# A change to a kernel

A Trainium2 kernel in raw Bass. Each change is traced through the code before it is run; then its result is given, and at the end why.

## The inputs

From the reference program:

~~~python
kernel_name = 'mk_adaln_d1_jaxref_r8_a32c88'
~~~

The reference program's inputs, by name, type and shape:

~~~text
L0_attn_hidden_states: float32 [4, 512, 512]
L0_attn_Wq: float32 [4096, 512]
L0_attn_Wkr: float32 [512, 512]
L0_attn_Wdk: float32 [512, 512]
L0_attn_Wupk: float32 [512, 512]
L0_attn_Wupv: float32 [1024, 512]
L0_attn_Wo: float32 [512, 4096]
L0_ffn_router_weight: float32 [64, 512]
L0_ffn_router_bias: float32 [64]
L0_ffn_expert_bias: float32 [64, 512]
L0_c: float32 [4, 512]
L0_wmod: float32 [512, 3072]
~~~

## The kernel

This version passes the check below. Parts that the changes do not touch are left out, as marked.

~~~python
from contextlib import ExitStack
import numpy as np
import concourse.bass as bass
from concourse import mybir
F32 = mybir.dt.float32
F32R = mybir.dt.float32r
ALU = mybir.AluOpType
ACT = mybir.ActivationFunctionType
P = 128
BATCH, SEQ, HID = 4, 512, 512
HEADS, KV, HD = 32, 8, 128
GROUP = HEADS // KV
LOW = 64
ROPE_HALF = 32
EXPERTS = 64
CH = HID // P
QT = SEQ // P
TILES = BATCH * QT
UNITS = KV * BATCH
ALL = UNITS * GROUP
# ... lines 21 to 24 left out
KVC = NOPE + HD
CAUSAL = P * QT * (QT + 1) // 2
# ... lines 27 to 33 left out
FIRST_CHUNKS = CHUNKS[4:]
# ... lines 35 to 48 stand in the diff
MOD_READ = [1, 2, 4, 7, 8, 10]
MOD_DONE = [1, 2, 6, 7, 8, 12]
def q_offset(qt):
    return P * qt * (qt + 1) // 2
def passes(a, b):
    return [(a[0], b[1]), (a[1], b[0]), (a[0], b[0])]
def place(u):
    return (u // SHARED, u % SHARED) if u < AGAIN else (u - AGAIN, BATCH - 1)
def last_unit(b):
    return AGAIN - SHARED + b if b < SHARED else UNITS - 1
# ... lines 59 to 74 left out
def build(nc, A, out):
    ctx = ExitStack()
    with ctx:
        F_RING, W_RING = 5, 4
        base = (nc.sbuf_base + 63) // 64 * 64
        class Region:
            def __init__(self, start):
                self.at = start
            def take(self, name, shape, dt=F32):
                t = nc.alloc_sbuf_tensor_at(name, shape, dt, offset=self.at)
                self.at += (4 * int(np.prod(shape[1:])) + 31) // 32 * 32
                return t
        whole = Region(base)
        ident = whole.take("ident", [P, P])
# ... lines 89 to 94 left out
        stage = [whole.take(f"stage{i}", [P, HID]) for i in range(2)]
        hi_start = whole.at
        lo_start = hi_start + 4 * BATCH * CH * SEQ
# ... lines 98 to 108 stand in the diff
        PT_hi = whole.take("PT_hi", [P, CAUSAL], F32R)
        PT = [PT_hi, whole.take("PT_lo", [P, CAUSAL], F32R)]
        PT_raw = whole.take("PT_raw", [P, CAUSAL])
        blocks = whole.take("blocks", [P, CAUSAL])
        blocks_v = blocks[:].rearrange("p (j s a) -> p s j a", j=SUBS, a=SUB)
        probs_at = whole.at
        probs = whole.take("probs", [P, CAUSAL])
# ... lines 116 to 146 left out
        gate1, shift2, scale2, gate2 = [], [], [], []
        for b in range(BATCH):
            under = Region(hi_start + b * hT_bytes)
            for tiles, n in ((gate1, "gate1"), (shift2, "shift2"), (scale2, "scale2"), (gate2, "gate2")):
                tiles.append(under.take(f"{n}_{b}", [P, HID]))
        x_in, h2T = stage[0], stage[1]
# ... lines 153 to 180 left out
        for j, at in enumerate((hi_start + 2 * hT_bytes, lo_start + 2 * hT_bytes,
                                hi_start + 3 * hT_bytes, lo_start + 3 * hT_bytes)):
            wmod.append(Region(at).take(f"wmod{j}", [P, CH, HID]))
        wmod += wmod[0:2]
        bank = {n: ctx.enter_context(nc.psum_tensor(f"bank_{n}", [P, 512], F32))
                for n in ("s3", "s2", "s1", "pv", "o0", "o1", "o2", "o3")}
# ... lines 187 to 190 left out
        vblocks_d = [nc.dram_tensor(f"vblocks{i}", [P, SEQ], F32).ap() for i in range(2)]
        v_raw = kv_raw[:].rearrange("p (i k a) -> p k i a", i=SUBS, a=SUB)
        v_parts = [[w[:].rearrange("p k (i a) -> p k i a", a=SUB) for w in ws] for ws in v]
        blocks_d = [nc.dram_tensor(f"blocks{i}", [P, CAUSAL], F32).ap() for i in range(2)]
        mod_d = nc.dram_tensor("mod_scratch", [4, BATCH, HID], F32).ap()
        wc_rows = wc_d.rearrange("g p c k -> (g p) (c k)")
        x_tiles = A["x"].rearrange("(b j p) n -> b p j n", p=P, j=QT)
        x_rows = A["x"].rearrange("(i p) n -> i p n", p=P)
        out_rows = out.rearrange("(i p) n -> i p n", p=P)
        wmod_v = A["wmod"].rearrange("(c p) (j n) -> j p c n", p=P, n=HID)
        LAST_UNIT = UNITS - 1
        def q_bank(t):
# ... lines 203 to 219 stand in the diff
            return ap.rearrange("p (i q a) -> p i q a", i=SUBS, a=SUB) if moved(t) else ap
        def queries_in_order(ap, t):
            return ap.rearrange("p (q i a) -> p i q a", i=SUBS, a=SUB) if moved(t) else ap
# ... lines 223 to 231 left out
        def sem(name):
            return ctx.enter_context(nc.semaphore(name))
# ... lines 234 to 240 left out
        d_ws = {n: sem(f"d_ws_{n}") for n in CHUNKS}
        d_wl = {n: sem(f"d_wl_{n}") for n in CHUNKS}
        d_tw = [sem(f"d_tw{i}") for i in range(2)]
# ... lines 244 to 250 stand in the diff
        act_pro, act_comb, act_h = sem("act_pro"), sem("act_comb"), sem("act_h")
        dve_pro, dve_mod, dve_ln, dve_xn, dve_h = (sem("dve_pro"), sem("dve_mod"), sem("dve_ln"), sem("dve_xn"),
                                                   sem("dve_h"))
# ... lines 254 to 257 left out
        pe_s, pe_qp, pe_pv = sem("pe_s"), sem("pe_qp"), sem("pe_pv")
        act_t, act_exp, act_norm, act_q, act_o = (sem("act_t"), sem("act_exp"), sem("act_norm"), sem("act_q"),
                                                  sem("act_o"))
        dve_s, dve_ri, dve_r, dve_o = (sem("dve_s"), sem("dve_ri"),
                                                      sem("dve_r"), sem("dve_o"))
        pool_a, pool_q = sem("pool_a"), sem("pool_q")
        pe_t, act_e, dve_e = sem("pe_t"), sem("act_e"), sem("dve_e")
        pe_v, pe_k, pe_op = sem("pe_v"), sem("pe_k"), sem("pe_op")
        act_v, act_k = sem("act_v"), sem("act_k")
# ... lines 267 to 276 stand in the diff
        def score_read(t, qt):
            return QT * (t + 1) - qt
# ... lines 279 to 289 left out
        def again(t):
            found = []
            for u in range(AGAIN, UNITS):
                found += [(f"wq{h}", u) for h in range(GROUP) if t == GROUP * u + h - 6]
                found += [(f"wo{h}", u) for h in range(GROUP) if t == GROUP * (u - 1) + h + 3]
# ... lines 295 to 309 stand in the diff
                pe.wait_ge(dve_pro, SILU)
# ... lines 311 to 313 left out
                for c in range(CH):
                    mm = pe.matmul(ps[0:BATCH, :], c_silu[:, c, :], wmod[j][:, c, :], start=(c == 0), stop=(c == CH - 1))
# ... lines 316 to 346 left out
            def wait_weights(u, name):
                g, b = place(u)
                if u >= AGAIN:
                    pe.wait_ge(d_wl[name], 32 * (g + 1))
                elif b == 0:
                    i = CHUNKS.index(name)
                    pe.wait_ge(pool_w, chunk_event(g if i < 4 else g - 1, i) + 1)
# ... lines 354 to 386 left out
            def scores(t, tiles):
# ... lines 388 to 396 left out
                for qt in tiles:
# ... lines 398 to 401 left out
                    for n, (q, k) in enumerate(passes(qT[t % 2], kT)):
                        mm = pe.matmul(score_bank[qt], q[:, qt * P:(qt + 1) * P], k[:, 0:(qt + 1) * P],
                                       start=(n == 0), stop=(n == 2))
                    mm.then_inc(pe_s, 1)
            def transpose_part(t, n):
                name, keys = T_PARTS[n]
# ... lines 408 to 419 stand in the diff
                            pe.wait_ge(act_norm, 2 * t + 2)
                        o = KEY_OFFSET[kb] - start + (qt - kb) * P
                        mm = pe.transpose(bank[name][:, o:o + P], row(t, qt)[:, kb * P:(kb + 1) * P], ident[:])
                mm.then_inc(pe_t, 1)
            def values(t):
                u, h = t // GROUP, t % GROUP
# ... lines 426 to 444 stand in the diff
            def out_head(t):
                u, h = t // GROUP, t % GROUP
                pe.wait_ge(dve_o, t + 1)
                wait_weights(u, f"wo{h}")
                if t == 0:
                    pe.wait_ge(dve_vt, 1)
# ... lines 451 to 474 stand in the diff
                    for c in range(CH):
                        mm = pe.transpose(bank[ps][:, c * P:(c + 1) * P], h2[i % F_RING][:, c * P:(c + 1) * P],
                                          ident[:])
                    mm.then_inc(transposed, 1)
            def ffn_logits(i, ps):
                if 0 <= i < TILES:
                    pe.wait_ge(h2T_copy, i + 1)
                    pe.wait_ge(d_router, 48)
                    for c in range(CH):
                        mm = pe.matmul(bank[ps][:, 0:EXPERTS], h2T[:, c * P:(c + 1) * P], router[:, c, :],
                                       start=(c == 0), stop=(c == CH - 1))
                    mm.then_inc(logits_done, 1)
            def ffn_weights_T(i, ps):
                if 0 <= i < TILES:
                    pe.wait_ge(weighed, i + 1)
                    pe.transpose(bank[ps][0:EXPERTS, 0:P], weight[i % W_RING][:], ident[:]).then_inc(wT, 1)
            def ffn_mix(i, ps):
                if 0 <= i < TILES:
                    pe.wait_ge(wT_copy, i + 1)
                    pe.matmul(bank[ps][:], weightT[i % W_RING][:], experts[:], start=True, stop=True).then_inc(
                        mix_done, 1)
            def tile_waits(*pairs, last=TILES - 1):
                for s, i in pairs:
                    if i >= 0:
                        pe.wait_ge(s, min(i, last) + 1)
            def step(t):
                u, h, n, before = t // GROUP, t % GROUP, ffn_tile(t), ffn_tile(t - 1)
                if before is not None:
                    tile_waits((wT_copy, before - 3), (h2T_copy, before - 1), last=EARLY_TILES - 1)
                scores(t + 1, QUERY_ORDER)
                if t == 0:
                    pe.wait_ge(dve_h, BATCH * CH)
                q_proj(t + 3)
                if h == 0 and u + 1 < UNITS:
# ... lines 509 to 515 stand in the diff
                    ffn_mix(early(n - 4), "s1")
                    ffn_logits(early(n - 2), "s2")
                if t > 0:
                    values(t - 1)
                if n is not None:
                    tile_waits((mixed, n - 4), last=EARLY_TILES - 1)
# ... lines 522 to 541 stand in the diff
            transpose_modulation()
# ... lines 543 to 588 left out
            pe.wait_ge(act_comb, COMBINED)
# ... lines 590 to 626 stand in the diff
                for m in range(CH):
                    act.activation(wdk[0][:, m, :], wdk_in[:, m, :], ACT.Copy).then_inc(split_w, 1)
# ... lines 629 to 664 left out
            def q_split(t):
                act.wait_ge(pool_a, t + 1)
                if t >= 2:
                    act.wait_ge(pe_s, 4 * (t - 1))
                act.activation(qT[t % 2][0][:], rot_c[:], ACT.Copy).then_inc(act_q, 1)
# ... lines 670 to 679 left out
            def exponentials(t, half):
                m = t % 2
                for qt in HALVES[half]:
                    act.wait_ge(dve_s, score_read(t, qt))
                    ins = act.activation(row(t, qt), row(t, qt), ACT.Exp, bias=row_min[m][:, qt:qt + 1], scale=-1.0,
                                         accum_out=row_sum[m][:, qt:qt + 1])
                ins.then_inc(act_exp, 1)
            def normalise(t, half):
                act.wait_ge(dve_ri, 2 * t + half + 1)
# ... lines 689 to 700 stand in the diff
                    act.wait_ge(pe_pv, t)
                for half in range(2):
                    at = slice(half * CAUSAL // 2, (half + 1) * CAUSAL // 2)
# ... lines 704 to 710 stand in the diff
                    act.wait_ge(transposed, i + 1)
                    if i > 0:
                        act.wait_ge(logits_done, i)
                    act.activation(h2T[:], bank[ps][:], ACT.Copy).then_inc(h2T_copy, 1)
            def ffn_exp(i):
                if 0 <= i < TILES:
                    s, w = small[i % F_RING], i % W_RING
                    act.wait_ge(minus_max, i + 1)
                    act.activation(logit[w][:], logit[w][:], ACT.Exp, bias=s[:, 5:6], accum_out=s[:, 6:7]).then_inc(
                        exp_done, 1)
            def ffn_weights_copy(i, ps):
                if 0 <= i < TILES:
                    act.wait_ge(wT, i + 1)
                    if i >= W_RING:
                        act.wait_ge(mix_done, i - W_RING + 1)
# ... lines 726 to 732 stand in the diff
                if h == 0:
# ... lines 734 to 736 left out
                exponentials(t + 1, 0)
                if h == 2 and u + 1 < UNITS:
                    k_split(u + 1)
                exponentials(t + 1, 1)
                normalise(t + 1, 0)
                normalise(t + 1, 1)
# ... lines 743 to 767 stand in the diff
            act.activation(c_exp[:], c_in[:], ACT.Exp, scale=-1.0).then_inc(act_pro, 1)
# ... lines 769 to 821 left out
            q_split(2)
            act.wait_ge(pe_comb, COMBINED)
            for s in d_wc:
# ... lines 825 to 845 stand in the diff
# ... lines 846 to 927 left out
            def v_split_lo(u):
                dve.wait_ge(act_v, u + 1)
                hi, lo = v_parts[u % 2]
                dve.tensor_tensor(lo, v_raw, hi.bitcast(F32), ALU.subtract).then_inc(dve_v, 1)
            def mask_and_max(t, half):
# ... lines 933 to 940 stand in the diff
                        dve.memset(wait_slot[:, qt:qt + 1], 0.0)
                    dve.tensor_tensor_reduce(row(t, qt), score_bank[qt], mask[:, SEQ - (qt + 1) * P:], -SCALE,
                                             -LOWEST, ALU.add, ALU.min, row_min[m][:, qt:qt + 1]).then_inc(dve_s, 1)
            def invert_sums(t, half):
# ... lines 945 to 955 stand in the diff
                dve.wait_ge(act_norm, 2 * t + 1)
                for qt in QUERY_ORDER:
                    if qt == 1:
# ... lines 959 to 962 left out
                    if qt == 3:
                        dve.transpose(blocks_v[:, KEY_OFFSET[3] // P], keys[:, 3])
                ins.then_inc(dve_tp, 1)
# ... lines 966 to 993 stand in the diff
                    dve.wait_ge(x1, i + 1)
                    if i >= F_RING:
                        dve.wait_ge(mixed, i - F_RING + 1)
# ... lines 997 to 1021 left out
            def ffn_shift(i):
                if 0 <= i < TILES:
                    b, m = i // QT, i % F_RING
                    dve.wait_ge(root, i + 1)
                    dve.wait_ge(scaled, i + 1)
                    dve.scalar_tensor_tensor(out=h2[m][:], in0=h2[m][:], scalar=small[m][:, 3:4], in1=shift2[b][:],
                                             op0=ALU.mult, op1=ALU.add).then_inc(shifted, 1)
# ... lines 1029 to 1037 left out
            def ffn_minus_max(i):
                if 0 <= i < TILES:
                    s = small[i % F_RING]
                    dve.wait_ge(bias, i + 1)
                    dve.tensor_scalar(s[:, 5:6], s[:, 4:5], -1.0, None, ALU.mult).then_inc(minus_max, 1)
            def ffn_largest(i):
                if 0 <= i < TILES:
                    s, w = small[i % F_RING], i % W_RING
                    dve.wait_ge(exp_done, i + 1)
                    dve.reciprocal(s[:, 7:8], s[:, 6:7])
                    dve.max(top8[i % F_RING][:], logit[w][:]).then_inc(top_done, 1)
            def ffn_replace(i):
                if 0 <= i < TILES:
                    w = i % W_RING
                    dve.wait_ge(top_done, i + 1)
                    if i >= W_RING:
                        dve.wait_ge(weighed, i - W_RING + 1)
                    dve.match_replace(rest[w][:], top8[i % F_RING][:], logit[w][:], 0.0).then_inc(replaced, 1)
            def ffn_choose(i):
                if 0 <= i < TILES:
                    w = i % W_RING
                    dve.wait_ge(replaced, i + 1)
                    dve.tensor_tensor(rest[w][:], logit[w][:], rest[w][:], ALU.subtract).then_inc(chosen, 1)
# ... lines 1061 to 1068 left out
            def ffn_top(i):
                ffn_largest(i)
                ffn_replace(i)
                ffn_choose(i)
                ffn_weigh(i)
            def ffn_out(i, ps, whole=False):
                if 0 <= i < TILES:
# ... lines 1076 to 1080 left out
                    if whole:
                        dve.wait_ge(mixed, i + 1)
                        done = 2 * (i - (TILES - 2))
                        dve.tensor_tensor(h2[m][:], h2[m][:], gate2[b][:], ALU.mult).then_inc(dve_end, 1)
                        dve.wait_ge(dve_end, done + 1)
                        dve.tensor_tensor(h2[m][:], h2[m][:], y[:, i, :], ALU.add).then_inc(dve_end, 1)
# ... lines 1087 to 1098 stand in the diff
                invert_sums(t + 1, 0)
                q_rope(t + 3)
                invert_sums(t + 1, 1)
                if h == 0 and u + 1 < UNITS:
                    k_rope(u + 1)
                if h == 2 and u + 1 < UNITS:
                    transpose_values(u + 1)
                if n is not None:
                    ffn_top(early(n - 3))
                    ffn_bias(early(n - 2), "s2")
                    ffn_minus_max(early(n - 2))
# ... lines 1110 to 1137 stand in the diff
            dve.reciprocal(c_exp[:], c_exp[:]).then_inc(dve_pro, 1)
            dve.wait_ge(dve_pro, 2)
            dve.tensor_tensor(c_silu[:], c_in[:], c_exp[:], ALU.mult).then_inc(dve_pro, 1)
# ... lines 1141 to 1194 left out
            dve.wait_ge(act_comb, COMBINED)
# ... lines 1196 to 1241 stand in the diff
                pool.wait_ge(dve_ln, 2 * (b + 1))
                pool.wait_ge(dve_pro, POWER)
                pool.tensor_scalar(ve[:, s], mean_var[:, s, 1], EPS, None, ALU.add).then_inc(pool_ln, 1)
# ... lines 1245 to 1254 left out
            def q_rope(t):
                pool.wait_ge(dve_r, t + 1)
                pool.tensor_tensor(rot_c[:], rot_c[:], rot_s[:], ALU.add).then_inc(pool_a, 1)
            def q_split(t):
                hi, lo = qT[t % 2]
                pool.wait_ge(act_q, t + 1)
                pool.tensor_tensor(lo[:], rot_c[:], hi[:].bitcast(F32), ALU.subtract).then_inc(pool_q, 1)
# ... lines 1262 to 1278 left out
            def ffn_gate(i):
                b, j = i // QT, i % QT
                if 0 <= i < EARLY_TILES:
# ... lines 1282 to 1287 stand in the diff
                    pool.wait_ge(aggregated, i + 1)
                    pool.tensor_scalar(small[m][:, 2:3], small[m][:, 1:2], EPS, None, ALU.add).then_inc(with_eps, 1)
                    pool.wait_ge(with_eps, i + 1)
# ... lines 1291 to 1305 left out
            def step(t):
# ... lines 1307 to 1309 left out
                if n is not None:
                    ffn_norm(early(n - 1))
                if h == 2 and u + 1 < UNITS:
                    k_split(u + 1)
                q_rope(t + 3)
                q_split(t + 3)
                if h == 0 and u + 1 < UNITS:
                    k_rope(u + 1)
                for g, i in pieces(t):
                    split_piece(CHUNKS[i], i % 2, chunk_event(g, i))
# ... lines 1320 to 1362 left out
            clear_y(2)
# ... lines 1364 to 1375 stand in the diff
                    sp.wait_ge(pe_mod, j - 3)
# ... lines 1377 to 1439 left out
            def load_values(u):
                sp.wait_ge(d_vw[u % 2], 16 * (u // 2 + 1))
                rows = vblocks_d[u % 2].rearrange("(i b) (j x) -> j b i x", b=SUB, j=SUBS)
                for j in range(SUBS):
                    to = kv_raw[j * SUB:(j + 1) * SUB, :].rearrange("p (i x) -> p i x", i=SUBS)
                    sp.dma_start(to, rows[j]).then_inc(d_vr[u % 2], 16)
            def load_transposed(t):
# ... lines 1447 to 1449 left out
                rows = blocks_d[t % 2].rearrange("(i b) (j x) -> j b i x", b=SUB, j=SUBS)
# ... lines 1451 to 1461 stand in the diff
                        sp.wait_ge(pool_w, chunk_event(KV - 1, 3) + 1)
                        sp.wait_ge(pe_qp, GROUP * last_unit(0) + GROUP)
# ... lines 1464 to 1466 left out
                    if i > 0:
                        sp.wait_ge(x1, i)
# ... lines 1469 to 1474 stand in the diff
                        sp.wait_ge(out_done, i + 1)
# ... lines 1476 to 1518 left out
            for t in range(ALL):
# ... lines 1520 to 1535 left out
                if moved(t + 1):
                    store_blocks(t + 1)
# ... lines 1538 to 1553 stand in the diff
        sync_program(nc.sync)
# ... lines 1555 to 1600 left out
~~~

## The check

Each version is built for the chip and then run in the instruction-level simulator with its race detector on. The run must end, and the outputs must be finite and agree with the reference within bounds. A version can fail by a data race, a semaphore race, a deadlock, NaN or inf, wrong values, a read of memory that it has not written, or a refusal by the build. The simulator fills memory that was never written with NaN and refuses most reads of bytes that still belong to an earlier tile.

## Change 1, to the kernel above

~~~diff
--- before.py
+++ after.py
@@ -35,14 +35,13 @@
 FIRST = len(FIRST_CHUNKS)
 SUB = 32
 SUBS = P // SUB
-BY_PE = ALL - 3
-SOON = ALL - GROUP
+BY_PE = ALL - 1
 FFN_FROM = (AGAIN - SHARED + 1) * GROUP + 3
 FFN_EVERY = 2
 EARLY_TILES = SHARED * QT
 KEY_ORDER = [0, 1, 3, 2]
 KEY_OFFSET = {0: 0, 1: 512, 3: 896, 2: 1024}
-T_PARTS = [("o0", [0]), ("o1", [1, 3]), ("o0", [2])]
+T_PARTS = [("s3", [0]), ("s2", [1, 3]), ("s1", [2])]
 QUERY_ORDER = [3, 2, 1, 0]
 COMBINED = KV // 2 * CH
 COMBINE_BANKS = ["s3", "s2"] * (COMBINED // 2 - 1) + ["s3", "o1"]
@@ -98,11 +97,19 @@
         hT = [whole.take(f"hT_{p}", [P, BATCH * CH, SEQ], F32R) for p in ("hi", "lo")]
         wq_at = whole.at
         wq = [whole.take(f"wq_{p}", [P, GROUP, CH, HD], F32R) for p in ("hi", "lo")]
+        wk_at = whole.at
         wk = [whole.take(f"wk_{p}", [P, CH, HD], F32R) for p in ("hi", "lo")]
         wv = [whole.take(f"wv_{p}", [P, CH, HD], F32R) for p in ("hi", "lo")]
         wo_at = whole.at
-        OT_end = [Region(at).take(f"OT_end_{p}", [P, GROUP, SEQ], F32R)
-                  for at, p in ((wq_at, "hi"), (wq_at + 4 * GROUP * CH * HD, "lo"))]
+        PT_end, OT_end = [], []
+        for at, p in ((wq_at, "hi"), (wq_at + 4 * GROUP * CH * HD, "lo")):
+            under_wq = Region(at)
+            PT_end.append(under_wq.take(f"PT_end_{p}", [P, CAUSAL], F32R))
+            OT_end.append(under_wq.take(f"OT_end_{p}", [P, SEQ], F32R))
+            assert under_wq.at <= at + 4 * GROUP * CH * HD
+        under_wk = Region(wk_at)
+        x_end = [under_wk.take(f"x_end{j}", [P, HID]) for j in range(QT)]
+        assert under_wk.at <= wo_at
         wo = [whole.take(f"wo_{p}", [P, GROUP, HID], F32R) for p in ("hi", "lo")]
         shared = whole.at
         OT = [whole.take(f"OT_{p}", [P, SEQ], F32R) for p in ("hi", "lo")]
@@ -203,17 +210,12 @@
             return bank["pv" if t < 3 else "s3"]
         def kv_bank(u):
             return bank["o3" if u == 0 else "s2"]
-        def out_bank(u, j):
-            return bank[f"o{j}" if u < LAST_UNIT else ("pv", "o3")[j % 2]]
+        def pv_bank(t):
+            return bank["pv" if moved(t) else "s3"]
         def heads_out(t):
-            if t // GROUP == LAST_UNIT:
-                return [w[:, t % GROUP, :] for w in OT_end]
-            return [w[:] for w in OT]
-        def soon(t):
-            return t >= SOON and t % GROUP == 0
+            return [w[:] for w in (OT if moved(t) else OT_end)]
         def row(t, qt):
-            buf = blocks if t == BY_PE + 1 else probs
-            return buf[:, q_offset(qt):q_offset(qt + 1)]
+            return probs[:, q_offset(qt):q_offset(qt + 1)]
         def moved(t):
             return t < BY_PE
         def queries(ap, t):
@@ -244,7 +246,7 @@
         d_tr = [sem(f"d_tr{i}") for i in range(2)]
         d_vw = [sem(f"d_vw{i}") for i in range(2)]
         d_vr = [sem(f"d_vr{i}") for i in range(2)]
-        d_xin, d_router = sem("d_xin"), sem("d_router")
+        d_xin, d_xend, d_router = sem("d_xin"), sem("d_xend"), sem("d_router")
         d_rows = [sem(f"d_rows{b}") for b in range(BATCH)]
         d_out = [sem(f"d_out{i}") for i in range(F_RING)]
         pe_mod, pe_comb, pe_xt, pe_modT = sem("pe_mod"), sem("pe_comb"), sem("pe_xt"), sem("pe_modT")
@@ -267,10 +269,10 @@
         dve_vt, dve_v, dve_kr, dve_y = sem("dve_vt"), sem("dve_v"), sem("dve_kr"), sem("dve_y")
         pool_ka, pool_k = sem("pool_ka"), sem("pool_k")
         act_w, pool_w = sem("act_w"), sem("pool_w")
-        (gated, x1, stat, aggregated, with_eps, root, normed, scaled, shifted, transposed, h2T_copy, logits_done,
+        (gated, residual, x1, stat, aggregated, with_eps, root, normed, scaled, shifted, transposed, h2T_copy, logits_done,
          bias, minus_max, exp_done, top_done, replaced, chosen, weighed, wT, wT_copy, mix_done, mixed, gated2,
          out_done) = (sem(f"f_{n}") for n in (
-             "gated", "x1", "stat", "aggregated", "with_eps", "root", "normed", "scaled", "shifted", "transposed",
+             "gated", "residual", "x1", "stat", "aggregated", "with_eps", "root", "normed", "scaled", "shifted", "transposed",
              "h2T", "logits", "bias", "minus_max", "exp", "top", "replaced", "chosen", "weighed", "wT", "wT_copy",
              "mix", "mixed", "gated2", "out"))
         dve_end = sem("dve_end")
@@ -295,15 +297,11 @@
                 found += [("wk", u)] if t == GROUP * (u - 2) + 1 else []
                 found += [("wv", u)] if t == GROUP * (u - 2) + 3 else []
             return found
-        def part_event(t, n):
-            return 3 * (t - BY_PE) + n
         def ffn_tile(t):
             n, rest = divmod(t - FFN_FROM, FFN_EVERY)
             return n if rest == 0 and 0 <= n < EARLY_TILES + 4 else None
         def early(i):
             return i if i < EARLY_TILES else -1
-        def at_end(i):
-            return i if i >= EARLY_TILES else -1
         def tensor_program(pe):
             def modulation(j):
                 ps = bank["o0" if j % 2 == 0 else "o1"]
@@ -408,12 +406,6 @@
                 start = KEY_OFFSET[keys[0]]
                 if n == 0:
                     pe.wait_ge(act_norm, 2 * t + 1)
-                    if t == BY_PE:
-                        pe.wait_ge(dve_y, QT * LAST_UNIT - 1)
-                    else:
-                        pe.wait_ge(dve_e, part_event(t, 0))
-                if n == 2:
-                    pe.wait_ge(dve_e, part_event(t, 1))
                 for kb in keys:
                     for qt in reversed(range(kb, QT)):
                         if n == 0 and qt == 1:
@@ -426,19 +418,19 @@
                 if moved(t):
                     pe.wait_ge(pool_t, 2 * t + 2)
                 else:
-                    pe.wait_ge(dve_e, part_event(t, 3))
+                    pe.wait_ge(dve_e, len(T_PARTS))
                 if h == 0:
                     pe.wait_ge(dve_v, u + 1)
-                if t > 0:
+                if t > 0 and moved(t):
                     pe.wait_ge(dve_o, t)
                 for kb in KEY_ORDER:
                     at, size = KEY_OFFSET[kb], (QT - kb) * P
-                    for n, (a, p) in enumerate(passes(v[u % 2], PT)):
+                    for n, (a, p) in enumerate(passes(v[u % 2], PT if moved(t) else PT_end)):
                         if moved(t):
                             to = bank["pv"][:].rearrange("p (i k) -> p i k", i=SUBS)[:, :, kb * SUB:P]
                             ps = p[:].rearrange("p (i k) -> p i k", i=SUBS)[:, :, at // SUBS:(at + size) // SUBS]
                         else:
-                            to, ps = bank["pv"][:, kb * P:SEQ], p[:, at:at + size]
+                            to, ps = pv_bank(t)[:, kb * P:SEQ], p[:, at:at + size]
                         mm = pe.matmul(to, a[:, kb, :], ps,
                                        start=(kb == 0 and n == 0), stop=(kb == KEY_ORDER[-1] and n == 2))
                 mm.then_inc(pe_pv, 1)
@@ -451,24 +443,11 @@
                 for j in range(QT):
                     if h == 0 and u > 0:
                         pe.wait_ge(dve_y, QT * (u - 1) + j + 2)
-                    for n, (o, w) in enumerate(passes(OT, wo)):
-                        mm = pe.matmul(out_bank(u, j)[:], o[:, j * P:(j + 1) * P], w[:, h, :],
+                    for n, (o, w) in enumerate(passes(heads_out(t), wo)):
+                        mm = pe.matmul(bank[f"o{j}"][:], o[:, j * P:(j + 1) * P], w[:, h, :],
                                        start=(h == 0 and n == 0), stop=(h == GROUP - 1 and n == 2))
                     if h == GROUP - 1:
                         mm.then_inc(pe_op, 1)
-            def out_last(j):
-                ps = out_bank(LAST_UNIT, j)
-                pe.wait_ge(dve_o, ALL)
-                if j >= 2:
-                    pe.wait_ge(dve_y, QT * LAST_UNIT + j)
-                pe.matmul(ps[:], ident[:], y[:, TILES - QT + j, :], start=True, stop=False)
-                for h in range(GROUP):
-                    if j == 0:
-                        wait_weights(LAST_UNIT, f"wo{h}")
-                    for n, (o, w) in enumerate(passes(OT_end, wo)):
-                        mm = pe.matmul(ps[:], o[:, h, j * P:(j + 1) * P], w[:, h, :],
-                                       start=False, stop=(h == GROUP - 1 and n == 2))
-                mm.then_inc(pe_op, 1)
             def ffn_transpose(i, ps):
                 if 0 <= i < TILES:
                     pe.wait_ge(shifted, i + 1)
@@ -509,7 +488,7 @@
                     k_proj(u + 1)
                 if h == 2 and u + 1 < UNITS:
                     v_proj(u + 1)
-                if t >= 2 and not soon(t - 1):
+                if t >= 2 and t < ALL - 2:
                     out_head(t - 2)
                 if n is not None:
                     pe.wait_ge(dve_s, score_read(t + 1, 0))
@@ -522,20 +501,8 @@
                     ffn_transpose(early(n - 1), "s1")
                     tile_waits((bias, n - 2), last=EARLY_TILES - 1)
                     ffn_weights_T(early(n - 3), "s2")
-                if soon(t):
-                    out_head(t - 1)
-            def last_step(t):
-                transpose_part(t, 0)
-                transpose_part(t, 1)
-                if t == BY_PE:
-                    values(t - 1)
-                if t + 1 < ALL:
-                    scores(t + 1, QUERY_ORDER[:2])
-                    transpose_part(t, 2)
-                    scores(t + 1, QUERY_ORDER[2:])
-                else:
-                    transpose_part(t, 2)
-                values(t)
+                if t == ALL - 2:
+                    out_head(t - 2)
             modulation(0)
             modulation(1)
             combine(0)
@@ -590,37 +557,41 @@
             pe.wait_ge(pool_h, BATCH * CH)
             for t in range(BY_PE):
                 step(t)
-            for t in range(BY_PE, ALL):
-                last_step(t)
-            for n in range(TILES - GROUP - 1, TILES):
-                j = n - (TILES - GROUP - 1)
-                if n == TILES - GROUP - 1:
-                    pe.wait_ge(dve_s, score_read(ALL - 1, 0))
-                tile_waits((bias, n - 3))
-                ffn_logits(at_end(n - 2), "s2")
-                tile_waits((mixed, n - 5))
-                ffn_mix(at_end(n - 4), "s3")
-                tile_waits((h2T_copy, n - 2))
-                ffn_transpose(at_end(n - 1), "o2")
-                tile_waits((wT_copy, n - 4))
-                ffn_weights_T(at_end(n - 3), "s1")
-                if j < QT:
-                    out_last(j)
-            a, b, c, d = range(TILES - QT, TILES)
-            pe.wait_ge(dve_y, QT * LAST_UNIT + QT)
-            ffn_mix(a, "pv")
+            out_head(ALL - 3)
+            for n in range(len(T_PARTS)):
+                transpose_part(BY_PE, n)
+            values(ALL - 2)
+            values(ALL - 1)
+            out_head(ALL - 2)
+            out_head(ALL - 1)
+            a, b, c, d = range(EARLY_TILES, TILES)
+            ffn_transpose(a, "pv")
+            ffn_logits(a, "s2")
+            tile_waits((h2T_copy, a))
+            ffn_transpose(b, "pv")
+            tile_waits((bias, a))
+            ffn_logits(b, "s2")
+            tile_waits((h2T_copy, b))
+            ffn_transpose(c, "pv")
+            ffn_weights_T(a, "s1")
             tile_waits((bias, b))
             ffn_logits(c, "s2")
-            ffn_transpose(d, "o0")
+            pe.wait_ge(dve_y, QT * UNITS - 3 + 1)
+            ffn_mix(a, "o0")
+            tile_waits((h2T_copy, c))
+            ffn_transpose(d, "pv")
             tile_waits((wT_copy, a))
             ffn_weights_T(b, "s1")
-            ffn_logits(d, "o1")
-            tile_waits((mixed, a - 1))
-            ffn_mix(b, "s3")
-            ffn_weights_T(c, "o3")
+            tile_waits((bias, c))
+            ffn_logits(d, "s2")
+            pe.wait_ge(dve_y, QT * UNITS + 1)
+            ffn_mix(b, "o1")
+            tile_waits((wT_copy, b))
+            ffn_weights_T(c, "s1")
             ffn_mix(c, "o2")
-            ffn_weights_T(d, "s2")
-            ffn_mix(d, "o0")
+            tile_waits((wT_copy, c))
+            ffn_weights_T(d, "s1")
+            ffn_mix(d, "o3")
         def scalar_program(act):
             def split_down():
                 act.wait_ge(d_wdk, 16)
@@ -689,12 +660,10 @@
                 for qt in HALVES[half]:
                     ins = act.activation(row(t, qt), row(t, qt), ACT.Copy, scale=row_inv[t % 2][:, qt:qt + 1])
                 ins.then_inc(act_norm, 1)
-            def split_part_hi(t, n):
+            def split_part_hi(n):
                 at, size = part_range(n)
-                if t == BY_PE:
-                    act.wait_ge(pe_pv, BY_PE)
-                act.wait_ge(pe_t, part_event(t, n + 1))
-                act.activation(PT[0][:, at:at + size], bank[T_PARTS[n][0]][:, 0:size], ACT.Copy).then_inc(act_e, 1)
+                act.wait_ge(pe_t, n + 1)
+                act.activation(PT_end[0][:, at:at + size], bank[T_PARTS[n][0]][:, 0:size], ACT.Copy).then_inc(act_e, 1)
             def split_moved_hi(t):
                 act.wait_ge(d_tr[t % 2], 16 * SUBS * (t // 2 + 1))
                 if t > 0:
@@ -704,7 +673,7 @@
                     act.activation(PT[0][:, at], PT_raw[:, at], ACT.Copy).then_inc(act_t, 1)
             def o_split_hi(t):
                 act.wait_ge(pe_pv, t + 1)
-                act.activation(queries_in_order(heads_out(t)[0], t), queries(bank["pv"][:], t),
+                act.activation(queries_in_order(heads_out(t)[0], t), queries(pv_bank(t)[:], t),
                                ACT.Copy).then_inc(act_o, 1)
             def ffn_h2T(i, ps):
                 if 0 <= i < TILES:
@@ -726,7 +695,7 @@
                     act.activation(weightT[i % W_RING][:], bank[ps][0:EXPERTS, 0:P], ACT.Copy).then_inc(wT_copy, 1)
             def step(t):
                 u, h, n = t // GROUP, t % GROUP, ffn_tile(t)
-                if t >= 2 and not soon(t - 1):
+                if t >= 2:
                     o_split_hi(t - 2)
                 if t > 0:
                     split_moved_hi(t - 1)
@@ -743,25 +712,9 @@
                 q_split(t + 3)
                 for g, i in pieces(t):
                     split_chunk(g, i)
-                if soon(t):
-                    o_split_hi(t - 1)
                 if n is not None:
                     ffn_h2T(early(n - 1), "s1")
                     ffn_weights_copy(early(n - 3), "s2")
-            def last_step(t):
-                if t == BY_PE:
-                    split_moved_hi(t - 1)
-                split_part_hi(t, 0)
-                split_part_hi(t, 1)
-                o_split_hi(t - 1)
-                split_part_hi(t, 2)
-                if t + 1 < ALL:
-                    exponentials(t + 1, 0)
-                    exponentials(t + 1, 1)
-                    normalise(t + 1, 0)
-                    normalise(t + 1, 1)
-                else:
-                    o_split_hi(t)
             act.dma_start(c_in[:], A["c"]).then_inc(d_c, 16)
             act.dma_start(ident[:], A["ident"]).then_inc(d_ident, 16)
             act.wait_ge(d_c, 16)
@@ -825,21 +778,25 @@
                 act.wait_ge(s, 16 * (COMBINED // 4))
             for t in range(BY_PE):
                 step(t)
-            for t in range(BY_PE, ALL):
-                last_step(t)
-            for n in range(TILES - GROUP - 1, TILES):
-                ffn_exp(at_end(n - 3))
-                ffn_h2T(at_end(n - 2), "o2")
-                ffn_weights_copy(at_end(n - 3), "s1")
-            b, c, d = range(TILES - QT + 1, TILES)
+            o_split_hi(ALL - 3)
+            split_moved_hi(ALL - 2)
+            for n in range(len(T_PARTS)):
+                split_part_hi(n)
+            o_split_hi(ALL - 2)
+            o_split_hi(ALL - 1)
+            a, b, c, d = range(EARLY_TILES, TILES)
+            ffn_h2T(a, "pv")
+            ffn_h2T(b, "pv")
+            ffn_exp(a)
+            ffn_h2T(c, "pv")
+            ffn_weights_copy(a, "s1")
             ffn_exp(b)
-            ffn_h2T(c, "o2")
-            ffn_h2T(d, "o0")
+            ffn_h2T(d, "pv")
+            ffn_weights_copy(b, "s1")
             ffn_exp(c)
-            ffn_weights_copy(b, "s1")
+            ffn_weights_copy(c, "s1")
             ffn_exp(d)
-            ffn_weights_copy(c, "o3")
-            ffn_weights_copy(d, "s2")
+            ffn_weights_copy(d, "s1")
         def vector_program(dve):
             def keep_modulation(j):
                 ps = bank["o0" if j % 2 == 0 else "o1"]
@@ -933,8 +890,6 @@
                 m = t % 2
                 if half == 0 and 0 < t <= BY_PE:
                     dve.wait_ge(dve_tp, t)
-                if half == 0 and t == BY_PE + 1:
-                    dve.wait_ge(d_tw[(BY_PE - 1) % 2], 16 * ((BY_PE - 1) // 2 + 1))
                 for qt in HALVES[half]:
                     if qt:
                         dve.wait_ge(pe_s, 4 * t + (4 if qt == 1 else 4 - qt))
@@ -945,11 +900,11 @@
                 m = t % 2
                 dve.wait_ge(act_exp, 2 * t + half + 1)
                 dve.reciprocal(row_inv[m][:, half_cols(half)], row_sum[m][:, half_cols(half)]).then_inc(dve_ri, 1)
-            def split_part_lo(t, n):
+            def split_part_lo(n):
                 at, size = part_range(n)
-                dve.wait_ge(act_e, part_event(t, n + 1))
-                dve.tensor_tensor(PT[1][:, at:at + size], bank[T_PARTS[n][0]][:, 0:size],
-                                  PT[0][:, at:at + size].bitcast(F32), ALU.subtract).then_inc(dve_e, 1)
+                dve.wait_ge(act_e, n + 1)
+                dve.tensor_tensor(PT_end[1][:, at:at + size], bank[T_PARTS[n][0]][:, 0:size],
+                                  PT_end[0][:, at:at + size].bitcast(F32), ALU.subtract).then_inc(dve_e, 1)
             def transpose_blocks(t):
                 if t > 0:
                     dve.wait_ge(d_tw[(t - 1) % 2], 16 * ((t - 1) // 2 + 1))
@@ -966,28 +921,28 @@
             def o_split_lo(t):
                 hi, lo = heads_out(t)
                 dve.wait_ge(act_o, t + 1)
-                dve.tensor_tensor(queries_in_order(lo, t), queries(bank["pv"][:], t),
+                dve.tensor_tensor(queries_in_order(lo, t), queries(pv_bank(t)[:], t),
                                   queries_in_order(hi.bitcast(F32), t), ALU.subtract).then_inc(dve_o, 1)
             def add_out(u, tiles=range(QT)):
                 for j in tiles:
-                    ps = out_bank(u, j)
+                    ps = bank[f"o{j}"]
                     i = place(u)[1] * QT + j
                     dve.wait_ge(pe_op, QT * u + j + 1)
                     dve.tensor_tensor(y[:, i, :], ps[:], y[:, i, :], ALU.add).then_inc(dve_y, 1)
             def gate_out(j):
-                ps = out_bank(LAST_UNIT, j)
                 dve.wait_ge(pe_op, QT * LAST_UNIT + j + 1)
-                if j == 0:
-                    dve.wait_ge(d_rows[BATCH - 1], 64)
-                dve.tensor_tensor(y[:, TILES - QT + j, :], ps[:], gate1[BATCH - 1][:], ALU.mult).then_inc(dve_y, 1)
+                dve.wait_ge(residual, j + 1)
+                dve.tensor_tensor(x_end[j][:], bank[f"o{j}"][:], gate1[BATCH - 1][:], ALU.mult).then_inc(dve_y, 1)
             def ffn_x1(i):
                 if 0 <= i < TILES:
-                    if i < TILES - QT:
+                    if i < EARLY_TILES:
                         dve.wait_ge(gated, i + 1)
+                        dve.wait_ge(d_xin, 16 * (i + 1))
+                        add = x_in
                     else:
-                        dve.wait_ge(dve_y, QT * LAST_UNIT + i - (TILES - QT) + 2)
-                    dve.wait_ge(d_xin, 16 * (i + 1))
-                    dve.tensor_tensor(y[:, i, :], y[:, i, :], x_in[:], ALU.add).then_inc(x1, 1)
+                        dve.wait_ge(dve_y, QT * LAST_UNIT + i - EARLY_TILES + 2)
+                        add = x_end[i - EARLY_TILES]
+                    dve.tensor_tensor(y[:, i, :], y[:, i, :], add[:], ALU.add).then_inc(x1, 1)
             def ffn_stats(i):
                 if 0 <= i < TILES:
                     m = i % F_RING
@@ -1087,12 +1042,12 @@
             def step(t):
                 u, h, n = t // GROUP, t % GROUP, ffn_tile(t)
                 mask_and_max(t + 1, 0)
-                if t >= 2 and not soon(t - 1):
+                if t >= 2:
                     o_split_lo(t - 2)
                 mask_and_max(t + 1, 1)
                 if n is not None:
                     ffn_norm(early(n - 1))
-                if h == 2 and u > 0 and not soon(t - 2):
+                if h == 2 and u > 0:
                     add_out(u - 1, range(2, QT))
                 if h == 0:
                     v_split_lo(u)
@@ -1110,28 +1065,11 @@
                     ffn_out(early(n - 4), "s1")
                 if moved(t + 1):
                     transpose_blocks(t + 1)
-                if h == 1 and u > 0 and not soon(t - 1):
+                if h == 1 and u > 0:
                     add_out(u - 1, range(2))
-                if soon(t):
-                    o_split_lo(t - 1)
-                    add_out(u - 1)
                 if n is not None:
                     ffn_x1(early(n))
                     ffn_stats(early(n))
-            def last_step(t):
-                has1 = t + 1 < ALL
-                split_part_lo(t, 0)
-                split_part_lo(t, 1)
-                if has1:
-                    mask_and_max(t + 1, 0)
-                split_part_lo(t, 2)
-                o_split_lo(t - 1)
-                if has1:
-                    mask_and_max(t + 1, 1)
-                    invert_sums(t + 1, 0)
-                    invert_sums(t + 1, 1)
-                else:
-                    o_split_lo(t)
             dve.wait_ge(act_pro, 1)
             dve.tensor_scalar(c_exp[:], c_exp[:], 1.0, None, ALU.add).then_inc(dve_pro, 1)
             dve.wait_ge(dve_pro, 1)
@@ -1196,46 +1134,42 @@
             transpose_blocks(0)
             for t in range(BY_PE):
                 step(t)
-            for t in range(BY_PE, ALL):
-                last_step(t)
-            for n in range(TILES - GROUP - 1, TILES):
-                j = n - (TILES - GROUP - 1)
-                ffn_largest(at_end(n - 3))
-                ffn_replace(at_end(n - 3))
-                ffn_center(at_end(n - 1))
-                ffn_choose(at_end(n - 3))
-                ffn_shift(at_end(n - 1))
-                ffn_weigh(at_end(n - 3))
-                if j:
-                    gate_out(j - 1)
-                ffn_bias(at_end(n - 2), "s2")
-                ffn_x1(at_end(n))
-                ffn_minus_max(at_end(n - 2))
-                ffn_stats(at_end(n))
-                ffn_out(at_end(n - 4), "s3")
-            a, b, c, d = range(TILES - QT, TILES)
-            ffn_center(d)
-            ffn_largest(b)
-            ffn_shift(d)
-            ffn_replace(b)
-            ffn_bias(c, "s2")
-            ffn_choose(b)
-            ffn_minus_max(c)
-            ffn_weigh(b)
-            ffn_out(a, "pv")
-            ffn_largest(c)
-            ffn_bias(d, "o1")
-            ffn_replace(c)
-            ffn_minus_max(d)
-            ffn_choose(c)
-            ffn_weigh(c)
-            ffn_largest(d)
-            ffn_replace(d)
-            ffn_choose(d)
-            ffn_weigh(d)
-            ffn_out(b, "s3")
+            o_split_lo(ALL - 3)
+            for n in range(len(T_PARTS)):
+                split_part_lo(n)
+            o_split_lo(ALL - 2)
+            o_split_lo(ALL - 1)
+            def begin(i):
+                gate_out(i - EARLY_TILES)
+                ffn_x1(i)
+                ffn_stats(i)
+            def modulate(i):
+                ffn_center(i)
+                ffn_shift(i)
+            def add_bias(i):
+                ffn_bias(i, "s2")
+                ffn_minus_max(i)
+            a, b, c, d = range(EARLY_TILES, TILES)
+            begin(a)
+            begin(b)
+            modulate(a)
+            begin(c)
+            modulate(b)
+            add_bias(a)
+            begin(d)
+            modulate(c)
+            ffn_top(a)
+            add_bias(b)
+            modulate(d)
+            ffn_top(b)
+            add_bias(c)
+            ffn_out(a, "o0")
+            ffn_top(c)
+            add_bias(d)
+            ffn_out(b, "o1")
+            ffn_top(d)
             ffn_out(c, "o2", whole=True)
-            ffn_out(d, "o0", whole=True)
+            ffn_out(d, "o3", whole=True)
         def pool_program(pool):
             def statistics(b):
                 s = slice(QT * b, QT * b + QT)
@@ -1282,6 +1216,14 @@
                     pool.wait_ge(d_rows[b], 64)
                     pool.wait_ge(dve_y, QT * last_unit(b) + j + 2)
                     pool.tensor_tensor(y[:, i, :], y[:, i, :], gate1[b][:], ALU.mult).then_inc(gated, 1)
+            def add_x(j):
+                i = EARLY_TILES + j
+                pool.wait_ge(d_rows[BATCH - 1], 64)
+                pool.wait_ge(dve_y, QT * (LAST_UNIT - 1) + j + 2)
+                pool.tensor_tensor(y[:, i, :], y[:, i, :], gate1[BATCH - 1][:], ALU.mult).then_inc(gated, 1)
+                pool.wait_ge(gated, i + 1)
+                pool.wait_ge(d_xend, 16 * QT)
+                pool.tensor_tensor(y[:, i, :], y[:, i, :], x_end[j][:], ALU.add).then_inc(residual, 1)
             def ffn_stats(i):
                 if 0 <= i < TILES:
                     m = i % F_RING
@@ -1364,12 +1306,14 @@
             clear_y(3)
             for t in range(BY_PE):
                 step(t)
+            add_x(0)
             split_moved_lo(BY_PE - 1)
-            for n in range(TILES - GROUP - 1, TILES):
-                ffn_stats(at_end(n))
-                ffn_out(at_end(n - 4))
-            ffn_out(TILES - QT)
-            ffn_out(TILES - QT + 1)
+            for j in range(1, QT):
+                add_x(j)
+            for i in range(EARLY_TILES, TILES):
+                ffn_stats(i)
+            ffn_out(EARLY_TILES)
+            ffn_out(EARLY_TILES + 1)
         def sync_program(sp):
             def load_wmod(j):
                 if j >= 4:
@@ -1451,11 +1395,11 @@
                 for j in range(SUBS):
                     to = PT_raw[j * SUB:(j + 1) * SUB, :].rearrange("p (i x) -> p i x", i=SUBS)
                     sp.dma_start(to, rows[j]).then_inc(d_tr[t % 2], 16)
-            def load_rows(b):
-                if b < BATCH:
-                    sp.wait_ge(pe_qp, GROUP * last_unit(b) + GROUP)
-                    for n, tiles in enumerate((gate1, shift2, scale2, gate2)):
-                        sp.dma_start(tiles[b][:], mod_d[n, b:b + 1, :].broadcast_to([P, HID])).then_inc(d_rows[b], 16)
+            def load_rows(b, rows=range(4)):
+                sp.wait_ge(pe_qp, GROUP * last_unit(b) + GROUP)
+                for n in rows:
+                    to = (gate1, shift2, scale2, gate2)[n][b]
+                    sp.dma_start(to[:], mod_d[n, b:b + 1, :].broadcast_to([P, HID])).then_inc(d_rows[b], 16)
             def ffn_load(i):
                 if 0 <= i < TILES:
                     if i == 0:
@@ -1469,6 +1413,10 @@
                     sp.dma_start(x_in[:], x_rows[i]).then_inc(d_xin, 16)
                     if i % QT == 0 and i // QT + 1 < SHARED:
                         load_rows(i // QT + 1)
+            def load_end(j):
+                sp.wait_ge(pe_v, UNITS)
+                sp.wait_ge(pe_k, UNITS)
+                sp.dma_start(x_end[j][:], x_rows[EARLY_TILES + j]).then_inc(d_xend, 16)
             def store_out(i):
                 if 0 <= i < TILES:
                     if i < TILES - 2:
@@ -1538,16 +1486,21 @@
                 n = ffn_tile(t)
                 if n is not None:
                     store_out(early(n - 4))
-                    if n < EARLY_TILES:
+                    if n + 1 < EARLY_TILES:
                         ffn_load(n + 1)
                 if t + 1 == FFN_FROM:
                     load_rows(0)
                     ffn_load(0)
-            load_rows(BATCH - 1)
-            for n in range(TILES - GROUP - 1, TILES):
-                ffn_load(at_end(n + 1) if n > EARLY_TILES - 1 else -1)
-                store_out(at_end(n - 4))
-            for i in range(TILES - QT, TILES):
+                if t in (ALL - 6, ALL - 5):
+                    load_end(2 * (t % 2))
+                    load_end(2 * (t % 2) + 1)
+                if t == ALL - 4:
+                    load_rows(BATCH - 1, [0])
+                if t == ALL - 3:
+                    load_rows(BATCH - 1, [1])
+                if t == ALL - 2:
+                    load_rows(BATCH - 1, [2, 3])
+            for i in range(EARLY_TILES, TILES):
                 store_out(i)
             for m, s in enumerate(d_out):
                 sp.wait_ge(s, 16 * len(range(m, TILES, F_RING)))
~~~

### Trace

1. Hunks, in order.
- Constants: `BY_PE` goes from `ALL - 3` to `ALL - 1`, `SOON` is removed, `T_PARTS` moves to s3/s2/s1.
- SBUF: `PT_end` and a one-head `OT_end` lie under `wq`; `x_end` lies under `wk`/`wv`.
- Helpers: `out_bank`, `soon`, `part_event`, `at_end` go; `pv_bank`, `heads_out`, `row` are rewritten.
- Semaphores: `d_xend` and `residual` are new.
- PE: `transpose_part` loses its dve_y/dve_e waits, `values` and `out_head` use the new buffers, `out_last` and `last_step` go, and a new tail is written.
- ACT and DVE: the `soon` branches and `last_step` go; new tails, `gate_out` and `ffn_x1` read `x_end`.
- Pool: `add_x` is new. SP: `load_rows` by row, `load_end`, new tail.

2. Numbers. `UNITS = KV * BATCH` = 32, `GROUP` = 4, `ALL` = 128. The old `BY_PE` is 125, the new one 127. With `BATCH` 4 and the printed `place`, the last batch is handled from `AGAIN` on. `for t in range(BY_PE): step(t)` used to end at t = 124; it now ends at t = 126 on PE, ACT, DVE and Pool.

3. `PT_end` space: 1280 floats are 5120 B, and `OT_end` adds 2048 B, total 7168 B in each half of `4 * GROUP * CH * HD` = 8192 B. `x_end` takes 4 × 2048 = 8192 B, and `wk` plus `wv` give 4 × 2048 B. Both asserts hold. T parts are 512, 384 + 128 = 512 and 256 columns, so each fits one bank.

4. Which calls in `step` look ahead? `scores(t + 1, ...)` at t = 126 gives head 127, which exists. `exponentials(t + 1, ...)`, `normalise(t + 1, ...)` and `mask_and_max(t + 1, ...)` do the same. `k_proj`, `v_proj`, `k_rope` and `k_split` sit under `u + 1 < UNITS`. The query chain is different: `q_proj(t + 3)` on PE, `q_rope(t + 3)` on DVE and Pool, `q_split(t + 3)` on ACT and Pool. The old last trip gives 124 + 3 = 127, exactly the last head. The new trips t = 125 and t = 126 give 128 and 129, which are no heads.

5. Is there a guard? ACT prints `def q_split(t):` followed directly by `act.wait_ge(pool_a, t + 1)`. Pool prints `def q_rope(t):` followed by `pool.wait_ge(dve_r, t + 1)`, and `def q_split(t):` with `pool.wait_ge(act_q, t + 1)`. None tests t against `ALL`. The calls stand at the level of the step body: on ACT, `q_split(t + 3)` follows `normalise(t + 1, 1)` at equal indentation. On Pool, `q_rope(t + 3)` follows the closed `k_split` branch. No printed line stops head 128.

6. What would satisfy these waits at t = 125? ACT needs `pool_a >= 129`. Pool adds the 129th only after `dve_r >= 129`, so DVE's `q_rope(128)` must really run, which needs a projection of head 128 by PE. The bodies of `q_proj` and of the DVE `q_rope` are left out, so both cases are followed.

7. Case one: those hidden bodies skip t >= 128. Then `dve_r` stops at 128 after heads 0 to 127. Pool stands at `pool.wait_ge(dve_r, 129)`, `pool_a` stays at 128, and ACT stands at `act.wait_ge(pool_a, 129)` inside step(125). ACT's later `split_moved_hi(125)` in step(126) and its tail never issue. PE's `values(125)` waits for `pool_t >= 252`, which Pool cannot supply. That is a cycle for ever.

8. Case two: they do not skip. Head 128 has u = 32, and `place(32)` is (32 − AGAIN, 3). If `q_proj` uses `wait_weights(u, "wq0")`, as the `wq{h}` chunk names suggest, it reaches `pe.wait_ge(d_wl[name], 32 * (g + 1))` with g one past that of unit 31. `again` lists reloads only for `u in range(AGAIN, UNITS)`, so no load for unit 32 is issued, and PE stops there. That too is a hang.

9. Suppose the hidden projection had no such wait. `load_rows(BATCH - 1, [0])` at t = 124 waits only for `pe_qp >= GROUP * 31 + 4` = 128, then writes `gate1[3]`, which lies at `hi_start + 3 * hT_bytes`. A projection of head 128 would read `hT` of batch 3 with nothing ordering it before that DMA. So running the extra heads would be a race on those bytes; this branch depends on the unseen body.

10. PSUM tail: does `transpose_part(127, 0)` into s3 overrun unread scores? It waits `act_norm >= 255` and, later, 256; normalising follows the exponentials, whose `dve_s` waits follow every read of the score banks. `values(127)` writes s3 after `dve_e >= 3`, when all parts are split. That closes.

11. `values(126)` writes pv; does it wait for head 125's split? `t > 0 and moved(t)` holds, so `dve_o >= 126` is awaited. `values(127)` skips it but uses s3. In the tail, `ffn_transpose(a, "pv")` waits `shifted`, behind DVE's `o_split_lo(ALL - 2)` and the last output sums, so pv is free.

12. `x_end`: `load_end` waits `pe_v` and `pe_k` at `UNITS`, the last readers of `wk`/`wv`. `add_x` waits `d_xend >= 64`, all four loads, and `gate_out` waits `residual` before overwriting `x_end[j]`. These close. `add_x` waits `dve_y >= QT * 31 + j + 2`, which accords with the one-increment offset of `clear_y` used by the early tiles.

13. Weighing: the tail's buffers and banks appear ordered, but steps 125 and 126 ask the query chain for heads 128 and 129. The printed ACT and Pool bodies wait unconditionally for counts of 129, which no real head supplies. A guard on PE or DVE alone would not release them, and the unguarded projection probably lacks its weights. The race of step 9 is the lesser possibility, and a hidden early return in the step bodies is the remaining chance of a pass. The forecast is a deadlock.

Verdict before the run: it deadlocks (chance of passing: 13 in 100).

### Result

The version deadlocked.

~~~text
DeadlockException: Deadlock detected!
simulate(): machine quiescent with 37 timeline(s) still parked — deadlock:
  core 0 I-15050: parked on SemWait { wait: SyncWait { sync_type: semaphore, id: 139, ant_name: Some("d_wl_wq0"), wait_mode: sem_ge_imm, wait_value: Some(288), wait_reg: None }, receive_overhead_ns: 29 }
  core 0 I-20183: parked on SemWait { wait: SyncWait { sync_type: semaphore, id: 183, ant_name: Some("pe_qp"), wait_mode: sem_ge_imm, wait_value: Some(129), wait_reg: None }, receive_overhead_ns: 11 }
  core 0 I-21938: parked on SemWait { wait: SyncWait { sync_type: semaphore, id: 192, ant_name: Some("dve_r"), wait_mode: sem_ge_imm, wait_value: Some(129), wait_reg: None }, receive_overhead_ns: 35 }
~~~

## Trying a fix

Step 8 found it: `d_wl_wq0` awaited at 288 is `32 * (8 + 1)`, from `place(32)`, head 128. Of 37 parked timelines three print; `pe_qp` and `dve_r` at 129 are the same chain. All five `t + 3` calls need guarding at their printed callers.

~~~diff
--- before.py
+++ after.py
@@ -484,5 +484,6 @@
                 if t == 0:
                     pe.wait_ge(dve_h, BATCH * CH)
-                q_proj(t + 3)
+                if t + 3 < ALL:
+                    q_proj(t + 3)
                 if h == 0 and u + 1 < UNITS:
                     k_proj(u + 1)
@@ -710,5 +711,6 @@
                 normalise(t + 1, 0)
                 normalise(t + 1, 1)
-                q_split(t + 3)
+                if t + 3 < ALL:
+                    q_split(t + 3)
                 for g, i in pieces(t):
                     split_chunk(g, i)
@@ -1053,5 +1055,6 @@
                     v_split_lo(u)
                 invert_sums(t + 1, 0)
-                q_rope(t + 3)
+                if t + 3 < ALL:
+                    q_rope(t + 3)
                 invert_sums(t + 1, 1)
                 if h == 0 and u + 1 < UNITS:
@@ -1254,6 +1257,7 @@
                 if h == 2 and u + 1 < UNITS:
                     k_split(u + 1)
-                q_rope(t + 3)
-                q_split(t + 3)
+                if t + 3 < ALL:
+                    q_rope(t + 3)
+                    q_split(t + 3)
                 if h == 0 and u + 1 < UNITS:
                     k_rope(u + 1)
~~~

The guards end the query chain at head 127 on PE, ACT, DVE and Pool alike, so no wait asks for 129 and `hT` has no reader after `pe_qp` reaches 128. Scores, values and the tail keep their counts. The first stop hid the new tail: its PSUM banks and `dve_y` counts appear to close, but left-out bodies on SP and Pool could still hold a race. Chance of passing: 72 in 100.

The patched version failed with a data race.

~~~text
RaceCondition: Single-core race (core 0)
WRITE(OT_hi_76) without proper synchronization with prior op READ(OT_hi_76) which is PE instruction #7251, but this WRITE is only synchronized with PE instructions through #7248.
Prior Instruction I-15104 :  PE Matmult out=[dt.float32@bank_o0_set:[[512, 128], [1, 512]]] in=[dt.float32r@wo_hi_74_set:[[2048, 128], [1, 512]], dt.float32r@OT_hi_76_set:[[512, 128], [1, 128]]] start_tensor_calc=False stop_tensor_calc=False tile_size=(128, 128) tile_position=(0, 0) 
Current Instruction I-6095 : ACT Activation wait:S[pe_pv]>=126 out=[dt.float32r@OT_hi_76_set:[[512, 128], [32, 4], [128, 4], [1, 32]]] in=[dt.float32@bank_pv_set:[[512, 128], [1, 512]], 0, 1, 0] func=ActivationFunctionType.Copy  update:S[act_o]++1
~~~

### A second try, on top of the first

The first fault is gone; another that it hid now shows. ACT writes `OT_hi` after waiting only `pe_pv >= 126`, which is `o_split_hi(125)` behind `values(125)`. The racing PE read goes into bank o0 three instructions beyond the synchronised #7248: it fits the third pass of `out_head(124)` for j = 0. The change skips `out_head(t - 2)` at its usual place when t = 126 and issues it at the step's end, after `values(125)`. No count that ACT awaits covers that read, and `out_head` increments `pe_op` only for the last head of a group, so head 124 offers no count to wait on. A repair must put head 124's reads ahead of `values(125)`, as in every other step. The tail already places `out_head(ALL - 3)` before `values(ALL - 2)`.

~~~diff
--- before.py
+++ after.py
@@ -490,5 +490,5 @@
                 if h == 2 and u + 1 < UNITS:
                     v_proj(u + 1)
-                if t >= 2 and t < ALL - 2:
+                if t >= 2:
                     out_head(t - 2)
                 if n is not None:
@@ -503,6 +503,4 @@
                     tile_waits((bias, n - 2), last=EARLY_TILES - 1)
                     ffn_weights_T(early(n - 3), "s2")
-                if t == ALL - 2:
-                    out_head(t - 2)
             modulation(0)
             modulation(1)
~~~

With `out_head(124)` before `values(125)`, `pe_pv` at 126 covers its reads. Its waits on DVE can be met: `dve_o` at 125 and `dve_y` up to 125 come from DVE's step 126, which needs only `scores(127)`, already issued, and the earlier `out_head(123)`. `values(126)` and `out_head(125)` keep their order. The tail beyond this point has not been checked by a run, so a further race or a wrong count there remains the risk. Chance of passing: 77 in 100.

The patched version passed the check.

The last run confirms both repairs together in the simulator; the patched version was not run on a chip. It cures both faults and adds no wait. It gives up the change's late `out_head(124)`. Four slips: "no wait asks for 129" holds for query counts alone, since PE's tail waits `dve_y` at `QT * UNITS + 1` = 129; "needs only `scores(127)`" omits `act_o` at 125, which `o_split_lo(124)` awaits; "come from DVE's step 126" holds in `dve_y` only for j = 2 and 3, since `add_out(30, range(2))` runs in DVE's step 125; and "A repair must" is too strict, since a separate buffer for head 125, or a count after `out_head(124)` that ACT awaits, would also keep that write off the read.

## Why change 1 failed

A wait for a count needs increments that add up to it. `again` lists no weights for unit 32, so `d_wl_wq0` never reaches 288, and the query chain behind that wait ends at one count per head, 128 in all. `ALL - 3` had protected it: the last trip asked for 124 + 3 = 127. A chip would be harmed too: the same wait has no increment to meet it.

The second fault has another rule: a buffer may be rewritten only when the write is ordered after its last read, here by a wait of ACT on a count of PE. In the passing kernel each head of the last unit had its own slice of `OT_end`; the change put heads 124 to 126 into the shared `OT` and issued `out_head(124)` after `values(125)`, so `pe_pv` at 126 did not cover its reads.

The trace in hindsight. The forecast was right. Steps 4 to 6 decided it; step 8, resting on left-out `q_proj` lines, matched the message, so step 7's case one did not occur; what step 7 calls a cycle would be a wait whose increment never comes. Step 9's conditional race was not run and cannot arise in the patched version, which has no head 128.

Step 1 is false in two places: `gate_out` writes `x_end` and does not read it, and `pv_bank` is new, not rewritten.

Step 12 is false: "`dve_y >= QT * 31 + j + 2`" should be `QT * (LAST_UNIT - 1) + j + 2`, that is `QT * 30 + j + 2`.

Step 13 is false: "the tail's buffers and banks appear ordered". The trace missed the race on `OT` between `out_head(124)` and `o_split_hi(125)`, which the first try's run exposed.

To carry over. When a change lengthens a loop whose body works ahead, recompute each look-ahead index at the new last trip and check that the loads and increments for that index exist. When it moves a read later, check that the next write to that buffer is still ordered after the read.
